# A change to a kernel

A Trainium2 kernel in raw Bass. Each change is traced through the code before it is run; then its result is given, and at the end why.

## The kernel

This version passes the check below. Parts that the changes do not touch are left out, as marked.

~~~python
from contextlib import ExitStack
import numpy as np
import concourse.bass as bass
from concourse import mybir
P = 128
ALU = mybir.AluOpType
ACT = mybir.ActivationFunctionType
AX_X = mybir.AxisListType.X
F32 = mybir.dt.float32
F32R = mybir.dt.float32r
BF16 = mybir.dt.bfloat16
U32 = mybir.dt.uint32
# ... lines 13 to 31 left out
):
    B, CH, S, D = x.shape
    E, _, F = W1.shape
    DC, SC, FC = D // P, S // P, F // P
    T = B * S
    CAP = int(CAP_FACTOR * T / E)
# ... lines 38 to 48 left out
    with ExitStack() as ctx:
        def sb(name, shape, dt=F32):
            return ctx.enter_context(nc.sbuf_tensor(name, shape, dt))
        def sem(name):
            return ctx.enter_context(nc.semaphore(name))
        bank = [ctx.enter_context(nc.psum_tensor(f"bank{i}", [P, 512], F32)) for i in range(8)]
# ... lines 55 to 113 left out
        edges_abs = tokens_mem[:, 0:4 * D].rearrange("p (c f s) -> p c f s", c=DC, f=2)
        xT = sb("xT", [P, 2, DC, S])
        xb = tokens_mem[:, 4 * D:8 * D].rearrange("p (b s d) -> p b s d", b=2, s=SC)
        val = sb("val", [P, 2, SC, VCOLS - 2])
        gate_in = sb("gate_in", [P, 2, SC, E])
        gate = sb("gate", [P, SC, E])
        score = tokens_mem[:, 10 * D:12 * D].rearrange("p (c s) -> p c s", c=SC)
        nmax = sb("nmax", [P, SC])
        rowc = sb("rowc", [P, SC])
        nbias = sb("nbias", [P, SC])
        prob = sb("prob", [P, SC, S])
        psumr = sb("psumr", [P, 2, SC])
        rinv = sb("rinv", [P, 2, SC])
        probT = sb("probT", [P, S + P])
        resid = sb("resid", [P, 2, SC, D])
        stats = sb("stats", [P, SC, 6])
        mv = sb("mv", [P, SC, 2])
        ve = sb("ve", [P, SC])
        nmean = sb("nmean", [P, SC])
        rstd = sb("rstd", [P, 2, SC])
        nmr = sb("nmr", [P, 2, SC])
        v2 = sb("v2", [P, SC])
        v2n = sb("v2n", [P, SC])
        v2e = sb("v2e", [P, SC])
        lone_scale = sb("lone_scale", [P, 2, SC])
        TR = 3
        trow = sb("trow", [P, TR, SC, ROW])
        lone = sb("lone", [P, 2, SC, D])
        lmax = sb("lmax", [P, SC])
        hit = sb("hit", [P, SC, E])
        hrank = sb("hrank", [P, SC, E])
        best = sb("best", [P, 2, SC])
        onehot = sb("onehot", [P, 2, SC, E], BF16)
        onehots = sb("onehots", [P, B + 1, E], BF16)
# ... lines 148 to 154 stand in the diff
        basep = sb("basep", [P, SC])
        slot = sb("slot", [P, TR, SC], U32)
        ein = images[:, 0:EIN].rearrange("p (e j r) -> p e j r", e=E, j=NS)
        einT_hi = sb("einT_hi", [P, 2, DC, CAP], F32R)
        einT_lo = sb("einT_lo", [P, 2, DC, CAP], F32R)
        def hidden_halves(n):
            if n >= FC * (E - 1) + 2:
                c = slice((n % FC) * CAP, (n % FC + 1) * CAP)
                return w_hi[:, E % 2, c], w_lo[:, E % 2, c]
            return h_hi[:, n % 3, :], h_lo[:, n % 3, :]
        h_hi = sb("h_hi", [P, 3, CAP], F32R)
        h_lo = sb("h_lo", [P, 3, CAP], F32R)
        sums = sb("sums", [P, DC, CAP])
        slot_index = tokens_mem[:, 8 * D:8 * D + CAP]
        def pick(b, s):
            return sums[:, s, :] if b == B - 1 else tokens_mem[:, s * CAP:(s + 1) * CAP]
        SUM_BANKS, TURNED, LAST_BANKS = (4, 5), ((2, 0), (2, D), (6, 0)), (3, 7, 4)
        y = tokens_mem[:, 0:2 * NS * D].rearrange("p (b j d) -> p b j d", b=2, j=NS)
        ystats = sb("ystats", [P, NS, 6])
        ymv = sb("ymv", [P, NS, 2])
        yve = sb("yve", [P, NS])
        ynmean = sb("ynmean", [P, NS])
        yrstd = sb("yrstd", [P, 2, NS])
        ynmr = sb("ynmr", [P, 2, NS])
        z = tokens_mem[:, 2 * NS * D:4 * NS * D].rearrange("p (b j d) -> p b j d", b=2, j=NS)
        taps_in = sem("taps_in")
        wr_in = sem("wr_in")
        mean_done = sem("mean_done")
        first_gray_ready = sem("first_gray_ready")
        gray_top_ready = sem("gray_top_ready")
        key_bias_in = sem("key_bias_in")
        late_z_ready = sem("late_z_ready")
        late_probs_ready = sem("late_probs_ready")
        late_turned = sem("late_turned")
        late_probT_ready = sem("late_probT_ready")
        late_attn_done = sem("late_attn_done")
        pick_ready = sem("pick_ready")
# ... lines 192 to 236 left out
        xb_ready = sem("xb_ready")
# ... lines 238 to 249 left out
        attn_done = sem("attn_done")
        resid_ready = sem("resid_ready")
        var_ready = sem("var_ready")
        rstd_ready = sem("rstd_ready")
        t_ready = sem("t_ready")
# ... lines 255 to 260 left out
        slot_ready = sem("slot_ready")
# ... lines 262 to 279 left out
        L = B - 1
        @block.sync
        def _(sp):
# ... lines 283 to 295 left out
            def store_lone(b):
                sp.wait_ge(lone_ready, b + 1)
                sp.dma_start(out_rows[b * S:(b + 1) * S].rearrange("(s p) d -> p s d", p=P), lone[:, b % 2]
                             ).then_inc(lone_out[b % 2], 16)
            def load_rows(e):
                full = CAP // P
                sp.dma_start(ein[:, e, 0:full, :],
                             dispatched[e * CAP:e * CAP + full * P].rearrange("(j p) r -> p j r", p=P)
                             ).then_inc(ein_in[e], 16)
                sp.dma_start(ein[0:CAP - full * P, e, full, :],
                             dispatched[e * CAP + full * P:(e + 1) * CAP]).then_inc(ein_in[e], 16)
            def fill_table(k):
                sp.dma_start(dispatched_w[:, k * KB:(k + 1) * KB, :],
                             blank[:, :].unsqueeze(1).broadcast_to([P, KB, ROW])).then_inc(blanked, 16)
            sp.dma_start(wq[:, :, :], Wq.rearrange("(p c) d -> p c d", c=DC)).then_inc(attn_w_in, 16)
            sp.dma_start(wk[:, :, 0:D], Wk.rearrange("(p c) d -> p c d", c=DC)).then_inc(attn_w_in, 16)
            sp.dma_start(pix[:, 0, :, 0, :], x[0, :, 0:P, :].rearrange("c p d -> p c d")).then_inc(first_pix, 16)
            sp.dma_start(pix[:, 0, :, 1, :], x[0, :, P:S, :].rearrange("c p d -> p c d")).then_inc(pix_in[0], 16)
            sp.dma_start(wv[:, :, :], Wv.rearrange("(c p) d -> p c d", p=P)).then_inc(wv_in, 16)
            sp.dma_start(wr[:, :, :], Wr.rearrange("(c p) e -> p c e", p=P)).then_inc(wr_in, 16)
            load_picture(1)
            for c in range(DC):
                sp.dma_start(bvc[:, c:c + 1], bv[c * P:(c + 1) * P].rearrange("(p o) -> p o", o=1)
                             ).then_inc(consts_in, 16)
            sp.dma_start(bvb[:, :], bv.rearrange("(o d) -> o d", o=1).broadcast_to([P, D])).then_inc(consts_in, 16)
            load_picture(2)
            load_picture(3)
            sp.wait_ge(pool_const, 2)
            for i in range(B + 2):
                if i < 2:
                    fill_table(2 * i)
                    fill_table(2 * i + 1)
                if i + 4 < B:
                    load_picture(i + 4)
                if 2 <= i < 6:
                    load_first((i - 2) // 2) if i % 2 == 0 else load_second((i - 2) // 2)
                if i == L:
# ... lines 333 to 339 stand in the diff
            for e in (1, 0, *range(2, E)):
# ... lines 341 to 350 stand in the diff
        @block.gpsimd
        def _(pool):
            steps = [0]
            def step(ins):
                steps[0] += 1
                ins.then_inc(pool_step, 1)
            def settle():
                pool.wait_ge(pool_step, steps[0])
            def link(ins):
                step(ins)
                settle()
            link(pool.memset(tap_mask[:, :, :], 0.0))
            for dy in range(TAPS):
                pool.affine_select(out=tap_mask[:, dy], in_=tap_mask[:, dy],
                                   compare_op=ALU.not_equal, fill=1.0, base=TAPS - dy,
                                   pattern=[[-1, SPAN]], channel_multiplier=1).then_inc(mask_ready, 1)
            for half in (gray_hi, gray_lo):
                step(pool.memset(half[:, :, :, 0:1].bitcast(F32), 0.0))
                step(pool.memset(half[:, :, :, PAD_COLS - 1:PAD_COLS].bitcast(F32), 0.0))
            settle()
            step(pool.memset(avg[:, :], 1.0 / D))
            link(pool.memset(ident[:, :], 0.0))
            pool.affine_select(out=ident[:, :], in_=ident[:, :], compare_op=ALU.not_equal, fill=1.0,
                               base=0, pattern=[[-1, P]], channel_multiplier=1).then_inc(pool_const, 1)
            link(pool.memset(blank[:, :], 0.0))
            pool.memset(blank[:, D + 1:D + 2].bitcast(U32), NOWHERE).then_inc(pool_const, 1)
            step(pool.memset(causal[:, :], 0.0))
            step(pool.memset(tri[:, :], 1.0))
            step(pool.memset(ones[:, :], 1.0))
            step(pool.memset(onehots[:, 0, :], 0.0))
            step(pool.memset(ymv[:, :, :], 1.0))
            settle()
            step(pool.affine_select(out=causal[:, S - P:S], in_=causal[:, S - P:S], compare_op=ALU.is_ge,
                                    fill=MASKED, base=0, pattern=[[-1, P]], channel_multiplier=1))
            step(pool.affine_select(out=tri[:, :], in_=tri[:, :], compare_op=ALU.is_ge, fill=0.0,
# ... lines 386 to 388 left out
            step(pool.iota(slot_index, pattern=[[1, CAP]], base=1, channel_multiplier=0,
                           allow_small_or_imprecise_dtypes=True))
            step(pool.iota(token_id[:, :], pattern=[[P, T // P]], base=0, channel_multiplier=1))
            settle()
            pool.memset(minus_half[:, 0:4], -0.5).then_inc(pool_const, 1)
            def scale_rows(b):
                pool.wait_ge(var_ready, b + 1)
                if b >= 2:
                    pool.wait_ge(t_ready, SC * (b - 1))
                    pool.wait_ge(lexp_ready, b - 1)
                link(pool.tensor_tensor(rstd[:, b % 2], ve[:, :], minus_half[:, 0:SC], ALU.pow))
                pool.tensor_tensor(nmr[:, b % 2], nmean[:, :], rstd[:, b % 2], ALU.mult).then_inc(rstd_ready, 1)
# ... lines 401 to 405 left out
            def scale_lone(b):
                link(pool.tensor_tensor(v2[:, :], rstd[:, b % 2], rstd[:, b % 2], ALU.mult))
                link(pool.tensor_tensor(v2n[:, :], v2[:, :], mv[:, :, 1], ALU.mult))
                link(pool.tensor_scalar(v2e[:, :], v2n[:, :], 1.0, EPS / 4, ALU.mult, ALU.add))
# ... lines 410 to 413 left out
            def gate_tokens(b):
# ... lines 415 to 417 left out
                pool.tensor_tensor(gate_in[:, b % 2], val[:, b % 2, :, XG:XG + E],
                                   const_gate[:, :].unsqueeze(1).broadcast_to([P, SC, E]), ALU.add
                                   ).then_inc(gate_in_ready, 1)
            def tally(b):
# ... lines 422 to 424 left out
                link(pool.tensor_tensor(onehots[:, b + 1, :], onehots[:, b, :], onehot[:, b % 2, 0, :], ALU.add))
                pool.tensor_tensor(onehots[:, b + 1, :], onehots[:, b + 1, :], onehot[:, b % 2, 1, :], ALU.add
                                   ).then_inc(tallied, 1)
            def scatter(b):
                pool.wait_ge(slot_ready, b + 1)
                pool.wait_ge(t_ready, SC * (b + 1))
                pool.wait_ge(factor_ready, b + 1)
                settle()
# ... lines 433 to 441 left out
            def add_blue(b):
                pool.wait_ge(blue_ready, b - 1)
                pool.wait_ge(warm_ready, b - 1)
                pool.tensor_tensor(red[:, b % 2], red[:, b % 2], pix[:, b % 2, 2], ALU.add).then_inc(gray_ready, 1)
            for i in range(B):
# ... lines 447 to 454 left out
                if i + 2 < B:
# ... lines 456 to 463 left out
            def scale_out(e):
# ... lines 465 to 467 left out
                link(pool.tensor_tensor(yrstd[:, e % 2], yve[:, :], minus_half[:, 0:NS], ALU.pow))
                pool.tensor_tensor(ynmr[:, e % 2], ynmean[:, :], yrstd[:, e % 2], ALU.mult).then_inc(yrstd_ready, 1)
# ... lines 470 to 475 left out
            def scatter_out(e):
                if e == 0:
                    for i in range(2):
                        pool.wait_ge(lone_out[i], 16 * (B // 2))
# ... lines 480 to 508 left out
        def _(act):
# ... lines 510 to 540 left out
            def project_values(b):
                act.wait_ge(v_done, b + 1)
                if b >= 2:
                    act.wait_ge(attn_done, b - 1)
# ... lines 545 to 563 left out
            def late_probs():
                act.wait_ge(pT_done, L)
                for n, s in enumerate((1, 0)):
# ... lines 567 to 570 left out
            def late_prob_t():
                act.wait_ge(pT_done, L + 1)
                act.wait_ge(attn_done, L)
# ... lines 574 to 576 left out
            def prob_t(b):
                act.wait_ge(pT_done, b + 1)
                if b >= 1:
                    act.wait_ge(attn_done, b)
                act.activation(probT[:, :], bank[7][:, 0:S + P], ACT.Copy).then_inc(probT_ready, 1)
            def norm_rows(b):
# ... lines 583 to 585 left out
                for s in range(SC):
                    act.activation(trow[:, b % TR, s, 0:D], resid[:, b % 2, s, :], ACT.Identity,
                                   bias=nmr[:, b % 2, s:s + 1], scale=rstd[:, b % 2, s:s + 1]).then_inc(t_ready, 1)
            def norm_lone(b):
                act.wait_ge(lone_scale_ready, b + 1)
                act.wait_ge(t_ready, SC * (b + 1))
                if b >= 2:
                    act.wait_ge(lone_out[b % 2], 16 * (b // 2))
                for s in range(SC):
                    ins = act.activation(lone[:, b % 2, s, :], trow[:, b % TR, s, 0:D], ACT.Copy,
                                         scale=lone_scale[:, b % 2, s:s + 1])
                ins.then_inc(lone_ready, 1)
# ... lines 598 to 630 left out
            for c in range(DC):
                ins = act.activation(wvT_hi[:, c, 0:D], bank[2][:, c * D:(c + 1) * D], ACT.Copy)
            ins.then_inc(wv_hi_ready, 1)
            for c in range(DC):
                edges(0, c)
            gray_high(1)
            tokens_high(0)
            act.wait_ge(setup_ev, 1)
            for i in range(B):
                if 1 <= i < L:
                    gray_high(i + 1)
                project_keys(i)
                project_values(i)
                row_constant(i)
                if i + 2 < B:
                    scale_blue(i + 2)
                elif i < L:
                    split_high(0)
                if i == L:
                    break
                if i >= 2:
                    norm_lone(i - 2)
                probs(i)
                edges(i + 1, 0)
                if i == L - 1:
                    split_high(1)
                prob_t(i)
                edges(i + 1, 1)
                if i >= 1:
                    route_exp(i - 1)
                tokens_high(i + 1)
                if i >= 1:
                    norm_rows(i - 1)
            late_probs()
# ... lines 665 to 672 stand in the diff
            def ein_t(e):
                if e >= 2:
                    act.wait_ge(h_done, FC * (e - 1))
                for c, b in enumerate((3, 7) if e else (0, 1)):
                    act.wait_ge(einT_done, DC * e + c + 1)
                    act.activation(einT_hi[:, e % 2, c, :], bank[b][:, 0:CAP], ACT.Copy).then_inc(einT_hi_ready, 1)
            def hidden(e, j):
                n = FC * e + j
                act.wait_ge(h_done, n + 1)
                if n >= 3:
                    act.wait_ge(h_used, min(n - 2, FC * (E - 1)))
                act.activation(hidden_halves(n)[0], bank[n % 2][:, 0:CAP], ACT.Relu).then_inc(h_hi_ready, 1)
            def store_sums(e):
                if e >= 1:
                    act.wait_ge(turned, e)
                for c in range(DC):
                    if c < DC - 1:
                        act.wait_ge(chunk_done, (DC - 1) * e + c + 1)
                    else:
                        act.wait_ge(h_used, FC * (e + 1))
                    act.activation(sums[:, c, :], bank[SUM_BANKS[c]][:, 0:CAP], ACT.Copy).then_inc(sum_ready, 1)
            def norm_out(e):
                act.wait_ge(yrstd_ready, e + 1)
                if e >= 2:
                    act.wait_ge(z_out[e % 2], 16 * NS * (e // 2))
                for j, (_, n) in enumerate(SLOTS):
                    ins = act.activation(z[0:n, e % 2, j, :], y[0:n, e % 2, j, :], ACT.Identity,
                                         bias=ynmr[0:n, e % 2, j:j + 1], scale=yrstd[0:n, e % 2, j:j + 1])
                ins.then_inc(z_ready, 1)
            ein_t(0)
            for e in range(E):
                for j in range(FC):
# ... lines 705 to 711 stand in the diff
                    if e >= 2 and j == 2:
                        norm_out(e - 2)
                    if e + 1 < E:
                        if j in (3, 4, 7):
                            split_high(4 * (e + 1) + (3, 4, 7).index(j))
                        if j == 5:
                            ein_t(e + 1)
        @block.vector
        def _(dve):
            steps = [0]
            def step(ins):
                steps[0] += 1
                ins.then_inc(dve_step, 1)
            def settle():
                dve.wait_ge(dve_step, steps[0])
            def link(ins):
                step(ins)
                settle()
            def make_gray(b):
                dve.wait_ge(pix_in[b % 2], 16 * (b // 2 + 1))
                link(dve.scalar_tensor_tensor(red[:, b % 2], pix[:, b % 2, 1], GRAY[1] / GRAY[0], pix[:, b % 2, 0],
                                              ALU.mult, ALU.add))
                dve.scalar_tensor_tensor(red[:, b % 2], pix[:, b % 2, 2], GRAY[2] / GRAY[0], red[:, b % 2],
                                         ALU.mult, ALU.add).then_inc(gray_ready, 1)
            def red_and_green(b):
                dve.wait_ge(pix_in[b % 2], 16 * (b // 2 + 1))
                dve.scalar_tensor_tensor(red[:, b % 2], pix[:, b % 2, 1], GRAY[1] / GRAY[0], pix[:, b % 2, 0],
                                         ALU.mult, ALU.add).then_inc(warm_ready, 1)
            def gray_low(b):
                dve.wait_ge(gray_hi_ready, b + 1)
                dve.tensor_tensor(gray_lo[:, b % 2, :, 1:D + 1], red[:, b % 2],
                                  gray_hi[:, b % 2, :, 1:D + 1].bitcast(F32), ALU.subtract).then_inc(gray_lo_ready, 1)
            def make_band(dx):
                dve.wait_ge(part_ready, dx + 1)
                for dy in range(1, TAPS):
                    for f in range(2):
                        tap = (f * TAPS + dy) * TAPS + dx
                        ins = dve.scalar_tensor_tensor(band[:, dx, f, :], tap_mask[:, dy], half_taps[:, tap:tap + 1],
                                                       band[:, dx, f, :], ALU.mult, ALU.add)
# ... lines 751 to 754 left out
                    if dy < TAPS - 1:
                        settle()
# ... lines 757 to 759 left out
            dve.tensor_scalar(half_taps[:, :], bank[4][:, 0:TAP_COLS], 0.5 * GRAY[0], None, ALU.mult).then_inc(scaled_ready, 1)
# ... lines 761 to 766 left out
            link(dve.scalar_tensor_tensor(red[:, 0, 0], pix[:, 0, 1, 0], GRAY[1] / GRAY[0], pix[:, 0, 0, 0],
                                          ALU.mult, ALU.add))
            dve.scalar_tensor_tensor(red[:, 0, 0], pix[:, 0, 2, 0], GRAY[2] / GRAY[0], red[:, 0, 0],
                                     ALU.mult, ALU.add).then_inc(gray_top_ready, 1)
            dve.wait_ge(pix_in[0], 16)
            link(dve.scalar_tensor_tensor(red[:, 0, 1], pix[:, 0, 1, 1], GRAY[1] / GRAY[0], pix[:, 0, 0, 1],
                                          ALU.mult, ALU.add))
            dve.scalar_tensor_tensor(red[:, 0, 1], pix[:, 0, 2, 1], GRAY[2] / GRAY[0], red[:, 0, 1],
                                     ALU.mult, ALU.add).then_inc(gray_ready, 1)
# ... lines 776 to 780 left out
            def tokens(b):
# ... lines 782 to 784 left out
                dve.tensor_tensor(xT[:, b % 2], edges_abs[:, :, 0, :], edges_abs[:, :, 1, :], ALU.add
# ... lines 786 to 796 left out
            def residual_in(b, s):
# ... lines 798 to 801 left out
                ins = dve.tensor_tensor(xb[:, b % 2, s, :], bank[2][:, s * D:(s + 1) * D], bvb[:, :], ALU.add)
                step(ins) if s < SC - 1 else ins.then_inc(xb_ready, 1)
            def keys_low(b):
                dve.wait_ge(yT_hi_ready, b + 1)
                for c in range(DC):
                    ins = dve.scalar_tensor_tensor(yT_lo[:, c, :], bank[3][:, c * S:(c + 1) * S],
                                                   key_bias[:, c:c + 1], yT_hi[:, c, :].bitcast(F32),
                                                   ALU.add, ALU.subtract)
                    if c < DC - 1:
                        step(ins)
                ins.then_inc(yT_ready, 1)
            def softmax_max(b):
                dve.wait_ge(scores_done, b + 1)
                if b >= 1:
                    dve.wait_ge(probs_ready, b)
                if b == L:
                    dve.wait_ge(rowc_ready, b + 1)
                    for n, s in enumerate((1, 0)):
                        m = (s + 1) * P
                        dve.tensor_tensor_reduce(score[:, s, 0:m], bank[6][:, s * S:s * S + m],
                                                 causal[:, S - m:S], -SCALE, -MASKED, ALU.add, ALU.min,
                                                 nmax[:, s:s + 1]).then_inc(nmax_ready, 1)
                        dve.wait_ge(nmax_ready, SC * b + n + 1)
                        dve.tensor_scalar(nbias[:, s:s + 1], nmax[:, s:s + 1], rowc[:, s:s + 1], rowc[:, s:s + 1],
                                          ALU.subtract, ALU.add).then_inc(nbias_ready, 1)
                    return
                for s in range(SC):
                    n = (s + 1) * P
                    dve.tensor_tensor_reduce(score[:, s, 0:n], bank[6][:, s * S:s * S + n],
                                             causal[:, S - n:S], -SCALE, -MASKED, ALU.add, ALU.min,
                                             nmax[:, s:s + 1]).then_inc(nmax_ready, 1)
                dve.wait_ge(rowc_ready, b + 1)
                for s in range(SC):
                    dve.wait_ge(nmax_ready, SC * b + s + 1)
                    dve.tensor_scalar(nbias[:, s:s + 1], nmax[:, s:s + 1], rowc[:, s:s + 1], rowc[:, s:s + 1],
                                      ALU.subtract, ALU.add).then_inc(nbias_ready, 1)
            def softmax_sum(b):
                if b == L:
                    dve.wait_ge(late_probs_ready, SC)
                else:
# ... lines 842 to 862 stand in the diff
                for s in range(SC):
                    step(dve.bn_aggr(mv[:, s, :], stats[:, s, :]))
                settle()
                step(dve.tensor_scalar(nmean[:, :], mv[:, :, 0], -1.0, None, ALU.mult))
                dve.tensor_scalar(ve[:, :], mv[:, :, 1], EPS, None, ALU.add).then_inc(var_ready, 1)
            def route(b):
                dve.wait_ge(attn_done, b + 1)
                dve.wait_ge(gate_in_ready, b + 1)
                settle()
                for s, at in enumerate((7, 5)):
                    step(dve.scalar_tensor_tensor(gate[:, s, :], bank[at][:, VG:VG + E], rinv[:, b % 2, s:s + 1],
                                                  gate_in[:, b % 2, s, :], ALU.mult, ALU.add))
                settle()
                link(dve.tensor_reduce(lmax[:, :], gate[:, :, :], AX_X, ALU.max))
                peak = lmax[:, :].unsqueeze(2).broadcast_to([P, SC, E])
                step(dve.tensor_tensor(hit[:, :, :], gate[:, :, :], peak, ALU.is_equal))
                if b >= 1:
                    dve.wait_ge(lexp_ready, b)
                dve.tensor_tensor(lsub[:, :, :], gate[:, :, :], peak, ALU.subtract).then_inc(lsub_ready, 1)
                settle()
                link(dve.tensor_tensor(hrank[:, :, :], hit[:, :, :], rank[:, :, :], ALU.mult))
                if b >= 2:
                    dve.wait_ge(tallied, b - 1)
                link(dve.tensor_reduce(best[:, b % 2], hrank[:, :, :], AX_X, ALU.max))
                dve.tensor_tensor(onehot[:, b % 2], rank[:, :, :],
                                  best[:, b % 2].unsqueeze(2).broadcast_to([P, SC, E]), ALU.is_equal
                                  ).then_inc(onehot_ready, 1)
# ... lines 890 to 911 stand in the diff
                if b >= TR:
                    dve.wait_ge(rows_out[b % TR], 16 * SC * (b // TR))
                dve.tensor_tensor(slot[:, b % TR, :], basep[:, :], over[:, :], ALU.add).then_inc(slot_ready, 1)
            dve.wait_ge(setup_mm, 2)
            key_banks = bank[3], bank[6]
            for c in range(DC):
                step(dve.tensor_copy(side[:, c, 2 * E:VCOLS - D], key_banks[c][:, D:D + 1].broadcast_to([P, 2])))
            step(dve.tensor_copy(key_bias[:, :], bank[4][:, 0:DC]))
            step(dve.tensor_scalar(bias_dot[:, :], bank[4][:, 2 * DC:2 * DC + 1], SCALE, None, ALU.mult))
            for c in range(DC):
                step(dve.tensor_copy(wqk_hi[:, c, :], key_banks[c][:, 0:D]))
            settle()
            step(dve.tensor_tensor(wqk_lo[:, 0, :], bank[3][:, 0:D], wqk_hi[:, 0, :].bitcast(F32), ALU.subtract))
            dve.tensor_tensor(wqk_lo[:, 1, :], bank[6][:, 0:D], wqk_hi[:, 1, :].bitcast(F32), ALU.subtract
                              ).then_inc(setup_ev, 1)
            dve.wait_ge(mean_done, 1)
            dve.wait_ge(wr_in, 16)
            dve.tensor_tensor(side[:, :, E:2 * E], wr[:, :, :],
                              bank[5][:, 0:E].unsqueeze(1).broadcast_to([P, DC, E]), ALU.subtract
                              ).then_inc(wr_centred, 1)
            dve.wait_ge(wv_hi_ready, 1)
            for c in range(DC):
                step(dve.tensor_tensor(wvT_lo[:, c, 0:D], bank[2][:, c * D:(c + 1) * D],
                                       wvT_hi[:, c, 0:D].bitcast(F32), ALU.subtract))
            make_gray(1)
            tokens(0)
            gray_low(1)
            tokens_low(0)
            dve.wait_ge(setup_mm, 4)
            step(dve.tensor_copy(side[:, :, 0:E], bank[5][:, BIAS_OUT:BIAS_OUT + DC * E].rearrange("p (c e) -> p c e", e=E)))
            step(dve.tensor_copy(const_gate[:, :], bank[5][:, BIAS_OUT + DC * E:BIAS_OUT + DC * E + E]))
            dve.wait_ge(wr_centred, 1)
            settle()
            link(dve.tensor_copy(wvT_hi[:, :, D:VCOLS], side[:, :, :]))
            dve.tensor_tensor(wvT_lo[:, :, D:VCOLS], side[:, :, :], wvT_hi[:, :, D:VCOLS].bitcast(F32),
                              ALU.subtract).then_inc(setup_ev, 1)
            dve.wait_ge(pool_const, 3)
            for i in range(L):
                if i >= 1:
                    route(i - 1)
                if 1 <= i < L:
                    gray_low(i + 1)
                keys_low(i)
                if i >= 1:
                    residual(i - 1)
                softmax_max(i)
                if i >= 1:
                    moments(i - 1)
# ... lines 960 to 966 stand in the diff
                else:
                    split_low(0)
                tokens(i + 1)
                if i >= 1:
                    factor(i - 1)
                if i == L - 1:
                    split_low(1)
                tokens_low(i + 1)
            route(L - 1)
            residual(L - 1)
            residual_in(L, 0)
            residual_in(L, 1)
# ... lines 979 to 991 stand in the diff
                    dve.wait_ge(einT_hi_ready, DC * e + c + 1)
                    ins = dve.tensor_tensor(einT_lo[:, e % 2, c, :], bank[b][:, 0:CAP],
                                            einT_hi[:, e % 2, c, :].bitcast(F32), ALU.subtract)
                    ins.then_inc(einT_ready, 1)
            def hidden(e, j):
                n = FC * e + j
                dve.wait_ge(h_hi_ready, n + 1)
                hi, lo = hidden_halves(n)
                dve.scalar_tensor_tensor(lo, bank[n % 2][:, 0:CAP], 0.0, hi.bitcast(F32), ALU.max, ALU.subtract
                                         ).then_inc(h_ready, 1)
            def expert_out(e):
                if e >= 2:
                    dve.wait_ge(z_ready, e - 1)
                dve.wait_ge(turned, e + 1)
                if e == 0:
                    dve.wait_ge(ein_in[0], 64)
                for j, (_, n) in enumerate(SLOTS):
                    at, o = TURNED[j]
                    dve.scalar_tensor_tensor(y[0:n, e % 2, j, :], bank[at][0:n, o:o + D],
                                             ein[0:n, e, j, D:D + 1], ein[0:n, e, j, 0:D],
                                             ALU.mult, ALU.add).then_inc(y_ready, 1)
            def expert_stats(e):
                for j, (_, n) in enumerate(SLOTS):
                    dve.wait_ge(y_ready, NS * e + j + 1)
                    step(dve.bn_stats(ystats[0:n, j, :], y[0:n, e % 2, j, :]))
            def expert_var(e):
                if e >= 1:
                    dve.wait_ge(yrstd_ready, e)
                settle()
                for j, (_, n) in enumerate(SLOTS):
                    step(dve.bn_aggr(ymv[0:n, j, :], ystats[0:n, j, :]))
                settle()
                if e < E - 2:
                    step(dve.tensor_scalar(ynmean[:, :], ymv[:, :, 0], -1.0, None, ALU.mult))
                    settle()
                dve.tensor_scalar(yve[:, :], ymv[:, :, 1], EPS, None, ALU.add).then_inc(yvar_ready, 1)
            def norm_late(e, j):
                n = SLOTS[j][1]
                dve.tensor_scalar(z[0:n, e % 2, j, :], y[0:n, e % 2, j, :], ymv[0:n, j, 0:1],
                                  yrstd[0:n, e % 2, j:j + 1], ALU.subtract, ALU.mult).then_inc(late_z_ready, 1)
# ... lines 1032 to 1056 left out
            for j, (_, n) in enumerate(SLOTS):
                dve.wait_ge(last_done, j + 1)
                dve.scalar_tensor_tensor(y[0:n, e % 2, j, :], bank[LAST_BANKS[j]][0:n, 0:D],
                                         ein[0:n, e, j, D:D + 1], ein[0:n, e, j, 0:D],
                                         ALU.mult, ALU.add).then_inc(y_ready, 1)
                dve.wait_ge(y_ready, NS * e + j + 1)
                link(dve.bn_stats(ystats[0:n, j, :], y[0:n, e % 2, j, :]))
                link(dve.bn_aggr(ymv[0:n, j, :], ystats[0:n, j, :]))
                dve.tensor_scalar(yve[:, j:j + 1], ymv[:, j, 1:2], EPS, None, ALU.add).then_inc(yvar_ready, 1)
# ... lines 1066 to 1068 left out
        def _(pe):
# ... lines 1070 to 1074 left out
            def setup_keys():
                pe.wait_ge(attn_w_in, 16 * 2)
                pe.wait_ge(key_bias_in, 16)
                for c, to in enumerate((bank[3], bank[6])):
# ... lines 1079 to 1142 left out
            def project_keys(b):
# ... lines 1144 to 1146 left out
                for t, (half, of_x) in enumerate(((wqk_hi, xT_hi), (wqk_lo, xT_hi), (wqk_hi, xT_lo))):
# ... lines 1148 to 1155 left out
            def tokens_as_rows(b):
                pe.wait_ge(xT_ready, b + 1)
                if b >= 1:
                    pe.wait_ge(xb_ready, b)
# ... lines 1160 to 1169 left out
                    t = slice(s * P, (s + 1) * P)
                    for k in range(DC):
                        ins = product(bank[s][:, 0:VCOLS], (xT_hi[:, b % 2, k, t], xT_lo[:, b % 2, k, t]),
                                      (wvT_hi[:, k, :], wvT_lo[:, k, :]), k == 0, k == DC - 1)
                ins.then_inc(v_done, 1)
            def scores(b):
                if b >= 1:
                    pe.wait_ge(nmax_ready, SC * b)
                pe.wait_ge(yT_hi_ready, b + 1)
                for t, (half, of_x) in enumerate(((yT_hi, xT_hi), (yT_hi, xT_lo), (yT_lo, xT_hi))):
                    if t == 2:
                        pe.wait_ge(yT_ready, b + 1)
                    for s in range(SC):
                        n = (s + 1) * P
                        for k in range(DC):
                            ins = pe.matmul(bank[6][:, s * S:s * S + n], half[:, k, s * P:(s + 1) * P],
                                            of_x[:, b % 2, k, 0:n], start=(t == s == k == 0),
                                            stop=(t == 2 and k == DC - 1), skip_group_check=True)
                ins.then_inc(scores_done, 1)
            def prob_t(b):
                pe.wait_ge(probs_ready, b + 1)
                if b >= 1:
                    pe.wait_ge(resid_ready, SC * b)
                    pe.wait_ge(onehot_ready, b)
                pe.transpose(bank[7][:, 0:P], prob[:, 0, 0:P], ident[:, :])
                pe.transpose(bank[7][:, P:2 * P], prob[:, 1, 0:P], ident[:, :])
                pe.transpose(bank[7][:, 2 * P:3 * P], prob[:, 1, P:2 * P], ident[:, :]).then_inc(pT_done, 1)
            def attend(b):
                pe.wait_ge(probT_ready, b + 1)
                pe.matmul(bank[7][:, 0:XG], probT[:, 0:P], val[:, b % 2, 0, 0:XG], start=True, stop=True)
                pe.matmul(bank[5][:, 0:XG], probT[:, P:2 * P], val[:, b % 2, 0, 0:XG], start=True, stop=False)
                pe.matmul(bank[5][:, 0:XG], probT[:, 2 * P:3 * P], val[:, b % 2, 1, 0:XG], start=False, stop=True
                          ).then_inc(attn_done, 1)
            def count(b):
# ... lines 1204 to 1210 stand in the diff
                pe.matmul(acc[:, o + E:o + 2 * E], ones[:, :], onehots[:, b, :], start=True, stop=False)
                pe.matmul(acc[:, o + E:o + 2 * E], ones[:, :], onehot[:, b % 2, 0, :], start=False, stop=False)
                pe.matmul(acc[:, o + E:o + 2 * E], tri[:, :], onehot[:, b % 2, 1, :], start=False, stop=True
                          ).then_inc(count_done, 1)
            def keep_warm(n):
                for _ in range(n):
                    pe.matmul(bank[3][:, :], xT_hi[:, 0, 0, 0:P], xT_hi[:, 0].rearrange("p c s -> p (c s)"),
                              start=True, stop=True)
            pe.wait_ge(row_ready, 1)
            pe.wait_ge(taps_in, 16)
            pe.matmul(bank[4][:, 0:TAP_COLS], one_row[:, :], taps[:, :], start=True, stop=True).then_inc(taps_spread, 1)
            pe.wait_ge(still_ready, 1)
            keep_warm(9)
            setup_keys()
            setup_biases()
            setup_values()
            for t in range(3):
                for c in range(DC):
                    convolve(0, c, (t,))
            setup_gate()
            pe.wait_ge(setup_ev, 1)
            tokens_as_rows(0)
            for i in range(B):
                project_keys(i)
                project_values(i)
                scores(i)
                if i >= 1:
                    count(i - 1)
                if i < L:
                    convolve(i + 1, 0)
                    convolve(i + 1, 1, (0, 1))
                    prob_t(i)
                    convolve(i + 1, 1, (2,))
                    attend(i)
                    tokens_as_rows(i + 1)
            keep_warm(4)
            def late_prob_t():
                pe.wait_ge(late_probs_ready, 1)
                pe.wait_ge(resid_ready, SC * L)
# ... lines 1250 to 1254 left out
            def late_attend():
                pe.wait_ge(probT_ready, L + 1)
                pe.matmul(bank[5][:, 0:XG], probT[:, P:2 * P], val[:, L % 2, 0, 0:XG], start=True, stop=False)
                pe.matmul(bank[5][:, 0:XG], probT[:, 2 * P:3 * P], val[:, L % 2, 1, 0:XG], start=False, stop=True
                          ).then_inc(late_attn_done, 1)
                pe.wait_ge(late_probT_ready, 1)
                pe.matmul(bank[7][:, 0:XG], probT[:, 0:P], val[:, L % 2, 0, 0:XG], start=True, stop=True
                          ).then_inc(attn_done, 1)
            late_prob_t()
            late_attend()
            def place(b):
                for c in range(DC):
                    for s in range(SC):
                        pe.wait_ge(pick_ready, SC * (b - L + 1) + s + 1)
                        pe.wait_ge(t_ready, SC * b + s + 1)
                        ins = pe.matmul(bank[c][:, 0:CAP], trow[:, b % TR, s, c * P:(c + 1) * P], pick(b, s),
# ... lines 1271 to 1274 left out
            def early_turn():
                pe.wait_ge(rowc_ready, B)
                pe.wait_ge(ein_in[0], 32)
                for c in range(DC):
                    for j, (o, n) in enumerate(SLOTS):
# ... lines 1280 to 1283 left out
            place(L - 1)
            count(L)
            place(L)
            def ein_t(e):
                pe.wait_ge(ein_in[e], 32)
                pe.wait_ge(einT_ready, DC * e)
                for c, b in enumerate((3, 7)):
                    for j, (o, n) in enumerate(SLOTS):
# ... lines 1292 to 1327 left out
            def turn_out(e):
# ... lines 1329 to 1331 left out
                for i, (o, m) in enumerate(SLOTS):
                    to, at = TURNED[i]
                    for c in range(DC):
                        ins = pe.transpose(bank[to][0:m, at + c * P:at + (c + 1) * P], sums[:, c, o:o + m],
# ... lines 1336 to 1371 left out
def kernel(**inputs):
# ... lines 1373 to 1382 left out
    for i, (shape, dtype) in enumerate(_OUTS):
# ... lines 1384 to 1389 left out
~~~

## The check

Each version is built for the chip and then run in the instruction-level simulator with its race detector on. The run must end, and the outputs must be finite and agree with the reference within bounds. A version can fail by a data race, a semaphore race, a deadlock, NaN or inf, wrong values, a read of memory that it has not written, or a refusal by the build. The simulator fills memory that was never written with NaN and refuses most reads of bytes that still belong to an earlier tile.

## Change 1, to the kernel above

~~~diff
--- before.py
+++ after.py
@@ -148,7 +148,7 @@
         lsub = sb("lsub", [P, SC, E])
         lexp = sb("lexp", [P, SC, E])
         lsum = sb("lsum", [P, SC])
-        mine = sb("mine", [P, SC, E])
+        mine = sb("mine", [P, 2, SC, E])
         place = sb("place", [P, SC])
         over = sb("over", [P, SC])
         base = sb("base", [P, SC])
@@ -333,7 +333,7 @@
                     for b in range(L - 1 - TR, L - 1):
                         sp.wait_ge(rows_out[b % TR], 16 * SC * (b // TR + 1))
                     load_rows(0)
-                if 2 <= i < B + 1:
+                if 2 <= i < L:
                     store_lone(i - 2)
             for i in range(TR):
                 sp.wait_ge(rows_out[i], 16 * SC * len(range(i, B, TR)))
@@ -341,10 +341,12 @@
                 if e == 0:
                     sp.wait_ge(early_turned, 1)
                 load_rows(e)
-            store_lone(L)
             for e in range(2, E):
                 load_first(e)
                 load_second(e)
+                if e == 2:
+                    for b in range(L - 2, B):
+                        store_lone(b)
             for i in range(2):
                 sp.wait_ge(lone_out[i], 16 * (B // 2))
                 sp.wait_ge(z_out[i], 16 * NS * (E // 2))
@@ -665,8 +667,6 @@
             late_prob_t()
             norm_rows(L - 1)
             route_exp(L - 1)
-            norm_lone(L - 2)
-            norm_lone(L - 1)
             norm_rows(L)
             route_exp(L)
             split_high(2)
@@ -705,7 +705,9 @@
                     hidden(e, j)
                     if j == 0:
                         split_high(4 * e + 3)
-                    if e == 0 and j == 1:
+                    if e == 0 and j in (2, 6):
+                        norm_lone(L - 2 if j == 2 else L - 1)
+                    if e == 1 and j == 2:
                         norm_lone(L)
                     if e >= 1 and j == 1:
                         store_sums(e - 1)
@@ -842,21 +844,31 @@
                     dve.wait_ge(probs_ready, b + 1)
                 step(dve.reciprocal(rinv[:, b % 2, :], psumr[:, b % 2, :]))
             def residual(b):
-                dve.wait_ge(late_attn_done if b == L else attn_done, 1 if b == L else b + 1)
+                dve.wait_ge(attn_done, b + 1)
                 settle()
                 dve.wait_ge(xb_ready, b + 1)
                 if b >= 2:
                     dve.wait_ge(t_ready, SC * (b - 1))
-                for s, at in ((1, 5), (0, 7)) if b == L else ((0, 7), (1, 5)):
-                    if b == L and s == 0:
-                        dve.wait_ge(attn_done, b + 1)
+                for s, at in enumerate((7, 5)):
                     dve.scalar_tensor_tensor(resid[:, b % 2, s, :], bank[at][:, 0:D],
                                              rinv[:, b % 2, s:s + 1], xb[:, b % 2, s, :], ALU.mult, ALU.add
                                              ).then_inc(resid_ready, 1)
+            def late_residual():
+                settle()
+                dve.wait_ge(xb_ready, L + 1)
+                dve.wait_ge(t_ready, SC * (L - 1))
+                for n, (s, at) in enumerate(((1, 5), (0, 7))):
+                    dve.wait_ge(attn_done if n else late_attn_done, L + 1 if n else 1)
+                    dve.scalar_tensor_tensor(resid[:, L % 2, s, :], bank[at][:, 0:D],
+                                             rinv[:, L % 2, s:s + 1], xb[:, L % 2, s, :], ALU.mult, ALU.add
+                                             ).then_inc(resid_ready, 1)
+                    dve.wait_ge(resid_ready, SC * L + n + 1)
+                    step(dve.bn_stats(stats[:, s, :], resid[:, L % 2, s, :]))
             def moments(b):
-                for n, s in enumerate((1, 0) if b == L else (0, 1)):
-                    dve.wait_ge(resid_ready, SC * b + n + 1)
-                    step(dve.bn_stats(stats[:, s, :], resid[:, b % 2, s, :]))
+                if b < L:
+                    for s in range(SC):
+                        dve.wait_ge(resid_ready, SC * b + s + 1)
+                        step(dve.bn_stats(stats[:, s, :], resid[:, b % 2, s, :]))
                 if b >= 1:
                     dve.wait_ge(lone_scale_ready, b)
                 settle()
@@ -890,22 +902,24 @@
             def factor(b):
                 dve.wait_ge(lexp_ready, b + 1)
                 dve.reciprocal(trow[:, b % TR, :, D], lsum[:, :]).then_inc(factor_ready, 1)
-            def assign(b):
+            def compare(b):
                 dve.wait_ge(count_done, b + 1)
                 dve.wait_ge(onehot_ready, b + 1)
                 count = bank[4][:, 0:SC * E].rearrange("p (s e) -> p s e", e=E)
-                step(dve.tensor_tensor(mine[:, :, :], onehot[:, b % 2], count, ALU.mult))
+                step(dve.tensor_tensor(mine[:, b % 2], onehot[:, b % 2], count, ALU.mult))
                 if b < L - 1:
                     step(dve.tensor_scalar(base[:, :], best[:, b % 2], -float(CAP), float(E * CAP - 1),
                                            ALU.mult, ALU.add))
                 settle()
                 if b >= L - 1:
                     for s in range(SC):
-                        dve.tensor_scalar(pick(b, s), slot_index, mine[:, s, 0:1], None, ALU.is_equal
+                        dve.tensor_scalar(pick(b, s), slot_index, mine[:, b % 2, s, 0:1], None, ALU.is_equal
                                           ).then_inc(pick_ready, 1)
+            def number(b):
+                if b >= L - 1:
                     step(dve.tensor_scalar(base[:, :], best[:, b % 2], -float(CAP), float(E * CAP - 1),
                                            ALU.mult, ALU.add))
-                link(dve.tensor_reduce(place[:, :], mine[:, :, :], AX_X, ALU.add))
+                link(dve.tensor_reduce(place[:, :], mine[:, b % 2], AX_X, ALU.add))
                 step(dve.tensor_scalar(over[:, :], place[:, :], float(CAP), float(NOWHERE), ALU.is_gt, ALU.mult))
                 step(dve.tensor_tensor(basep[:, :], base[:, :], place[:, :], ALU.add))
                 settle()
@@ -960,7 +974,8 @@
                 residual_in(i, 0)
                 residual_in(i, 1)
                 if i >= 1:
-                    assign(i - 1)
+                    compare(i - 1)
+                    number(i - 1)
                 softmax_sum(i)
                 if i + 2 < B:
                     red_and_green(i + 2)
@@ -979,13 +994,15 @@
             keys_low(L)
             softmax_max(L)
             moments(L - 1)
-            assign(L - 1)
+            compare(L - 1)
             softmax_sum(L)
-            residual(L)
+            late_residual()
             moments(L)
             route(L)
             factor(L - 1)
-            assign(L)
+            compare(L)
+            number(L - 1)
+            number(L)
             factor(L)
             def ein_t(e):
                 for c, b in enumerate((3, 7) if e else (0, 1)):
@@ -1204,7 +1221,10 @@
                 pe.wait_ge(onehot_ready, b + 1)
                 if b >= 1:
                     pe.wait_ge(tallied, b)
-                    pe.wait_ge(slot_ready, b)
+                    if b == L:
+                        pe.wait_ge(pick_ready, SC)
+                    else:
+                        pe.wait_ge(slot_ready, b)
                 o, acc = 0, bank[4]
                 pe.matmul(acc[:, o:o + E], ones[:, :], onehots[:, b, :], start=True, stop=False)
                 pe.matmul(acc[:, o:o + E], tri[:, :], onehot[:, b % 2, 0, :], start=False, stop=True)
~~~

### Trace

1. Hunks in order.
 - `mine` becomes `[P, 2, SC, E]`.
 - SP: in-loop `store_lone` stops at `i < L`. Stores L-2, L-1 and L now follow `load_second(2)`.
 - ACT: `norm_lone(L-2)` and `norm_lone(L-1)` move to expert 0, j 2 and 6. `norm_lone(L)` moves to expert 1, j 2.
 - DVE: `residual` loses its L case. `late_residual` interleaves `bn_stats`, and `moments` skips them at L.
 - DVE: `assign` splits into `compare` (mine, pick, bank 4) and `number` (base, place, over, basep, slot).
 - DVE loop: `compare(i-1)`, then `number(i-1)`.
 - DVE tail: `compare(L-1)` … `compare(L)`, `number(L-1)`, `number(L)`.
 - PE: `count(L)` waits `pick_ready >= SC` in place of `slot_ready >= L`.
 The code uses `SC` as 2 throughout. B is not printed; B = 8, L = 7 serves as the example.

2. Loop trips, b = 0..5. `compare(b)` writes `mine[:, b % 2]` and `base` and settles. `number(b)` skips its base write and reduces `mine[:, b % 2]`. The instruction sequence equals the old `assign`. For b = 0, 3 and 5 nothing but the address of `mine` differs.

3. Does a tail read lose its data? `number(6)` reads `mine[:, 0]` and `best[:, 0]`. `compare(7)` writes `mine[:, 1]`, and `route(7)` writes `best[:, 1]` and `onehot[:, 1]`. The delayed reads keep their own half. The old single `mine` would have been overwritten; the new index prevents it.

4. Bank 4. `count(7)` overwrites counts read by `tensor_tensor(mine[:, b % 2], onehot[:, b % 2], count, ...)` of `compare(6)`. That read is a `step`, and `settle()` waits for it before the two picks increment `pick_ready`. PE's wait for 2 therefore covers the read. `number(6)` does not touch bank 4. Only `compare(6)` can have raised `pick_ready` by then, since `compare(7)` needs `count_done` 8. One set of increments meets the wait. `place(6)` wants 1 and 2, `place(7)` wants 3 and 4, and the order of increments gives exactly those.

5. `number(6)` and `number(7)` back to back. The `slot` add of 6 reads `over` and `basep` and raises only `slot_ready`. Can `over` of 7 be written under that read? Between them stands `link(dve.tensor_reduce(place...))`, a later DVE instruction whose completion is awaited. The Trainium skill's PSUM page states that the VectorE queue is strict FIFO. The add is ahead of the reduce, and `over` follows the settle. `base` of 7 overwrites a value whose reader in `basep` was stepped and settled in 6. `place` of 7 has its readers settled likewise. `slot` uses halves 6 % 3 = 0 and 7 % 3 = 1. Reuse waits remain: `rows_out[0]` and `rows_out[1]` at 64, met by scatters 0, 3 and 1, 4.

6. Does delaying `slot_ready` 7 make a cycle? `scatter(6)` on Pool now needs `compare(7)`, hence `count(7)`, hence `tallied` 7 and `place(6)`. `scatter(6)` already waited for `factor_ready` 7, and `factor(6)` was already behind `route(7)`. So `gate_in_ready` 8 and `lone_scale_ready` 7 had to come before it on Pool. The only new Pool predecessor is `tally(6)`. The Pool order in lines 447-463 is left out. `tally(6)` needs one-hots made long before factor 6, so nothing printed puts it behind the scatter. `place(6)` needs `t_ready` 14, given by ACT `norm_rows(6)`, which does not depend on number 6.

7. `late_residual`. `settle()` covers the `rinv` reciprocal and the `bn_aggr` readers of `stats` from `moments(6)`. `t_ready` 12 covers the `norm_rows(5)` reads of `resid[:, 1]`. Row block 1 waits `late_attn_done` 1 and reads bank 5; block 0 waits `attn_done` 8 and reads bank 7. While DVE reads bank 5, PE writes bank 7, so banks differ. `resid_ready` becomes 15, then 16, and each is awaited before its `bn_stats`. `moments(7)` then waits `lone_scale_ready` 7 and settles before `bn_aggr`. Both `stats` halves are stepped, so the aggregation is ordered.

8. Sources of the delayed `norm_lone`. Rows 5, 6 and 7 sit in `trow` slots 2, 0 and 1. The last `norm_rows(7)` writes slot 1, whose former row 4 was read by `norm_lone(4)` at i = 6. No later row touches slots 2 or 0. `lone_scale[:, 1]` is read by `norm_lone(5)` and written by Pool's `scale_lone(7)`. The guard would be in lines 410-413, which are left out. It must already order scale 7 after the reader of scale 5.

9. If that guard counts `lone_ready` 6, Pool now waits for ACT at expert 0, j = 2. Does hidden(0,0..2) need Pool afterwards? The early `load_rows(0)` waits only scatters up to b = 5. Rows 6 and 7 enter through `place`. `ein_t(1)`, which needs every scatter, comes at j = 5, after `norm_lone(5)` at j = 2. The j = 6 call comes after it, but no `scale_lone(8)` exists to wait for it. The chain runs forward, provided `scatter(5)` precedes `scale_lone(7)` on Pool (left out).

10. Output slots of `lone`. In-loop stores are b = 0..4.
 - `norm_lone(5)` wants `lone_out[1] >= 32`: stores 1 and 3.
 - `norm_lone(6)` wants `lone_out[0] >= 48`: stores 0, 2 and 4.
 - `norm_lone(7)` wants `lone_out[1] >= 48`: store 5, now issued at e = 2 on SP.
 Store 5 is ahead of stores 6 and 7 in SP order, and the ACT call is at expert 1, j = 2. SP must first pass `load_first(2)` and `load_second(2)`, whose waits are left out. The loads of experts 0 and 1 are both issued inside the picture loop, which suggests that two sets coexist and that load 2 waits only for expert 0's splits. The last of these on ACT is `split_high(3)` at expert 0, j = 0. Even a wait for split 7 (expert 1, j = 0) falls before j = 2.

11. SP then blocks in `store_lone(7)` until expert 1, j = 2. Weights 3 are queued behind it, and they are first split at expert 2, j = 3, so no cycle arises. Both `lone_out` semaphores still reach 64. `scatter_out(0)` waits for both, and `z_ready` 1 comes only at expert 2, j = 2. Each full count is needed, as the Trainium skill's DMA page requires. The next DMA of the same parity is issued only after `norm_lone` waited out the earlier ones, so no partial count can be mixed.

12. `mine` grows by SC·E·4 bytes per partition, which is tens of bytes; the total cannot be formed. All its users stay on DVE in SBUF with the same operand forms. Every printed use carries the new index, including `mine[:, b % 2, s, 0:1]`, a `[P, 1]` scalar.

13. Weighing. The riskiest new access is `count(L)` overwriting bank 4 before `number(L-1)`. It is closed by the `settle()` ahead of the picks and by `pe.wait_ge(pick_ready, SC)`. The riskiest order is `norm_lone(L)` waiting for store L-2 behind `load_second(2)`, and it appears acyclic. Residual risk lies in the unseen Pool and SP waits, as a deadlock. The forecast is a pass.

Verdict before the run: it passes the check (chance of passing: 79 in 100).

### Result

The version passed the check. It also gave the right result on a Trainium2 chip.

## Why change 1 passed

A near version deadlocked:

~~~text
DeadlockException: Deadlock detected!
simulate(): machine quiescent with 21 timeline(s) still parked — deadlock:
  core 0 I-100: parked on SemWait { wait: SyncWait { sync_type: semaphore, id: 133, ant_name: Some("rows_out0"), wait_mode: sem_ge_imm, wait_value: Some(96), wait_reg: None }, receive_overhead_ns: 0 }
  core 0 I-1983: parked on SemWait { wait: SyncWait { sync_type: semaphore, id: 193, ant_name: Some("count_done"), wait_mode: sem_ge_imm, wait_value: Some(8), wait_reg: None }, receive_overhead_ns: 11 }
[cut]
~~~

From that version to this one:

~~~diff
--- before.py
+++ after.py
@@ -1222,5 +1222,8 @@
                 if b >= 1:
                     pe.wait_ge(tallied, b)
-                    pe.wait_ge(slot_ready, b)
+                    if b == L:
+                        pe.wait_ge(pick_ready, SC)
+                    else:
+                        pe.wait_ge(slot_ready, b)
                 o, acc = 0, bank[4]
                 pe.matmul(acc[:, o:o + E], ones[:, :], onehots[:, b, :], start=True, stop=False)
~~~

The weak place is the delayed `number(L - 1)`. The DVE tail now runs `compare(L - 1)` … `compare(L)`, `number(L - 1)`. `compare(L)` waits for the `count_done` that `count(L)` raises, and only `number(L - 1)` brings `slot_ready` to L.

The near version kept `pe.wait_ge(slot_ready, b)` for b = L. PE then waited for `number(L - 1)`, which stood behind `compare(L)` in DVE's own order, which waited for PE: a cycle. The message fits. `count_done` is awaited at 8, that is `compare(7)`, so L = 7 and B = 8. `rows_out0` at 96 is 16 · 2 · 3, for scatters 0, 3 and 6; `scatter(6)` needs `slot_ready` 7. PE's own parked wait is in the cut part, so it is likely `slot_ready` 7.

`pe.wait_ge(pick_ready, SC)` breaks the cycle, because `compare(6)` raises both picks before `compare(7)`. It also keeps bank 4 safe: the only reader of the counts, the `mine` product, is a `step` that `settle()` waits for before the picks. `mine[:, b % 2]` keeps `compare(7)` from overwriting what `number(6)` still has to reduce. The rule comes from the code and the message: a wait must not need an increment that stands behind its own dependent.

The trace in hindsight. The forecast was right. Step 4 decided it: the picks of `compare(6)` meet PE's wait and follow the settled read of bank 4. 

The trace treated that line mainly as protection of bank 4. Step 6 looked for a cycle through Pool and never stated the shorter one, PE to `compare(7)` to `number(6)`, that the old `slot_ready` wait would close.

Steps 6, 8, 9 and 10 rested partly on left-out Pool lines, the `lone_scale` guard and the load waits. The pass settles these doubts for the simulator: no deadlock and no detected race. The chip run gave the right result too. The example B = 8, L = 7 is confirmed by `count_done` 8.

To carry over. When a consumer stage is split and its second half moves behind a later wait on the same engine, check every semaphore that the second half raises: a producer needed by that later wait must not wait on it; an increment from the first half, placed after the last read of the shared bank, can serve instead.
